# A change to a kernel

A Trainium2 kernel in raw Bass. Each change is traced through the code before it is run; then its result is given, and at the end why.

## The inputs

From the reference program:

~~~python
kernel_name = 'mk_gnn_ffn_d1_gnn_r8_7a94a8'
_drawn_inputs = setup_inputs
def setup_inputs(seed: int=0):
    np.random.seed(seed)
    _w = jnp.asarray
    def _rec_inputs():
        import jax
        import jax.numpy as jnp
        _gk = jax.random.key(seed)
        x = -0.0003713 + 1 * jax.random.normal(jax.random.fold_in(_gk, 1), (6250, 256), jnp.float32)
        src = jax.random.randint(jax.random.fold_in(_gk, 2), (100000,), 0, 6250, jnp.int32)
        dst = jnp.minimum((6250 * jax.random.uniform(jax.random.fold_in(_gk, 3), (100000,)) ** 2.0).astype(jnp.int32), 49999)
        _o = jnp.argsort(dst, stable=True)
        src = src[_o]
        dst = dst[_o]
        return (x, src, dst)
    x, src, dst = _rec_inputs()
    def _L0_gnn_setup():
        import jax, jax.numpy as jnp
        import numpy as np
        N, E, D_IN, D_OUT = (6250, 200000, 256, 256)
        key = jax.random.key(seed)
        k1, k2, k3, k4, k5, k6 = jax.random.split(key, 6)
        x = jax.random.normal(k1, (N, D_IN), dtype=jnp.float32)
        edge_index = jax.random.randint(k2, (2, E), 0, N, dtype=jnp.int64)
        s = 1.0 / np.sqrt(D_IN)
        W1 = jax.random.uniform(k3, (D_OUT, D_IN), minval=-s, maxval=s, dtype=jnp.float32)
        b1 = jax.random.uniform(k4, (D_OUT,), minval=-s, maxval=s, dtype=jnp.float32)
        W2 = jax.random.uniform(k5, (D_OUT, D_IN), minval=-s, maxval=s, dtype=jnp.float32)
        b2 = jax.random.uniform(k6, (D_OUT,), minval=-s, maxval=s, dtype=jnp.float32)
        return {'x': x, 'W1': W1, 'b1': b1, 'W2': W2, 'b2': b2, 'edge_index': edge_index}
    _L0_gnn_all = _L0_gnn_setup()
    _L0_gnn_in = {k: v for k, v in _L0_gnn_all.items() if k in ('W1', 'b1', 'W2', 'b2')}
    del _L0_gnn_all
    def _L0_ffn_setup():
        import jax, jax.numpy as jnp
        import numpy as np
        B, S, D, H, E, K = (8, 1024, 256, 1024, 8, 2)
        key = jax.random.key(seed)
        ks = jax.random.split(key, 7)
        s_in = 1.0 / np.sqrt(D)
        s_hid = 1.0 / np.sqrt(H)
        return {'x': jax.random.normal(ks[0], (B, S, D), dtype=jnp.float32), 'Wg': jax.random.uniform(ks[1], (E, D), jnp.float32, -s_in, s_in), 'bg': jax.random.uniform(ks[2], (E,), jnp.float32, -s_in, s_in), 'W1': jax.random.uniform(ks[3], (E, H, D), jnp.float32, -s_in, s_in), 'b1': jax.random.uniform(ks[4], (E, H), jnp.float32, -s_in, s_in), 'W2': jax.random.uniform(ks[5], (E, D, H), jnp.float32, -s_hid, s_hid), 'b2': jax.random.uniform(ks[6], (E, D), jnp.float32, -s_hid, s_hid)}
    _L0_ffn_all = _L0_ffn_setup()
    _L0_ffn_in = {k: v for k, v in _L0_ffn_all.items() if k in ('Wg', 'bg', 'W1', 'b1', 'W2', 'b2')}
    del _L0_ffn_all
    return {'x': x, 'src': src, 'dst': dst, 'L0_gnn_W1': _L0_gnn_in['W1'], 'L0_gnn_b1': _L0_gnn_in['b1'], 'L0_gnn_W2': _L0_gnn_in['W2'], 'L0_gnn_b2': _L0_gnn_in['b2'], 'L0_ffn_Wg': _L0_ffn_in['Wg'], 'L0_ffn_bg': _L0_ffn_in['bg'], 'L0_ffn_W1': _L0_ffn_in['W1'], 'L0_ffn_b1': _L0_ffn_in['b1'], 'L0_ffn_W2': _L0_ffn_in['W2'], 'L0_ffn_b2': _L0_ffn_in['b2']}
def setup_inputs(seed=0):
    import zlib
    import numpy as np
    out = dict(_drawn_inputs(seed))
    spreads = {}
    factors = {'L0_ffn_b1': 6.405, 'L0_ffn_b2': 5.036}
    for name, (base, spread) in spreads.items():
        noise = np.random.default_rng([zlib.crc32(name.encode()), seed]).standard_normal(out[name].shape)
        drawn = base * np.exp(spread * noise) if base else spread * noise
        out[name] = jnp.asarray(drawn.astype(out[name].dtype))
    for name, factor in factors.items():
        out[name] = (out[name] * factor).astype(out[name].dtype)
    return out
~~~

## The kernel

This version passes the check below. Parts that the changes do not touch are left out, as marked.

~~~python
from contextlib import ExitStack
import concourse.bass as bass
from concourse import mybir
ALU = mybir.AluOpType
ACT = mybir.ActivationFunctionType
AX = mybir.AxisListType
F32 = mybir.dt.float32
F16 = mybir.dt.float16
I32 = mybir.dt.int32
U16 = mybir.dt.uint16
ENG = mybir.EngineType
P = 128
N = 6250
D = 256
DK = D // P
H = 1024
HB = H // P
E = 8
K = 2
EDGES = 100000
NT = -(-N // P)
TAIL = N - (NT - 1) * P
U = 7
NB = NT // U
NP = NT * P
W = D + 1
EPS = 1e-5
EP = 125
EC = EDGES // EP
COLS = [229, 278, 293]
def most_blocks(n, buckets, size):
    return (n + buckets * (size - 1)) // size
R = 16
CH = [-(-most_blocks(EP * c, NT, P) // R) * R for c in COLS]
CH0 = [sum(CH[:g]) for g in range(len(CH))]
NCH = sum(CH)
CMAX, CHMAX = max(COLS), max(CH)
PER = [32, 24, 20]
RB = 13
RT = -(-NT // RB)
LOOPED = [c // p * p for c, p in zip(COLS, PER)]
NPS = 4
T = 256
TT = T // P
TILES = most_blocks(K * N, E, T)
TILES += TILES % 2
SLOTS = TILES * T
SC = SLOTS // P
RING = 4
COLS_E = K * NT
PER_E = 12
class Count:
    def __init__(self):
        self.at = 0
        self.k = 0
    def enter(self, i, per, first=0):
        self.before, self.per = self.at + self.k, per
        self.at, self.k = self.before + (i - first) * per, 0
    def leave(self, trips):
        assert self.k == self.per
        self.at, self.k = self.before + trips * self.per, 0
    def value(self):
        return self.at + self.k
    def up(self):
        self.k += 1
        return self.value()
def gnn_moe(nc, x, src, dst, gw1t, gw2t, gb1, gb2, wgt, bg, w1, b1, w2, b2, out):
    ytab = nc.dram_tensor("ytab", [NP, D], F32, kind="Internal").ap()
    xtab = nc.dram_tensor("xtab", [NP, D], F32, kind="Internal").ap()
    ztab = nc.dram_tensor("ztab", [K * N + SLOTS, D], F32, kind="Internal").ap()
    with ExitStack() as ctx:
        def sb(name, shape, dt=F32):
            return ctx.enter_context(nc.sbuf_tensor(name, shape, dt))
        def sem(name):
            return ctx.enter_context(nc.semaphore(name))
        bank = [ctx.enter_context(nc.psum_tensor(f"bank{i}", [P, 512], F32)) for i in range(8)]
        ident = sb("ident", [P, P])
        ones = sb("ones", [P, P])
        before = sb("before", [P, P])
        iota = sb("iota", [P, P])
        iota_q = sb("iota_q", [P, P], F16)
# ... lines 82 to 86 left out
        agg = sb("agg", [P, NT * W])
        agg3 = agg[:, :].rearrange("p (t w) -> p t w", w=W)
        xn = sb("xn", [P, U, D])
        xnT = sb("xnT", [P, U, D])
        yout = sb("yout", [P, U, D])
# ... lines 92 to 100 left out
        rowidx = sb("rowidx", [P, NCH], I32)
        minus = sb("minus", [P, NCH])
        offs = sb("offs", [1, NCH], I32)
        stage = sb("stage", [P, R], I32)
        away = sb("away", [P, 2, P])
        onehot = sb("onehot", [P, NPS, P])
        tot = sb("tot", [P, NT])
        nbuck = sb("nbuck", [P, 4])
        nbuck_i = sb("nbuck_i", [P, 2], I32)
        diag = sb("diag", [P, NT])
        base = sb("base", [P, len(COLS), RT * RB])
        ge = sb("ge", [P, CHMAX])
        zeros = sb("zeros", [P, CMAX], F16)
# ... lines 114 to 120 left out
        texp = sb("texp", [1, TILES], I32)
# ... lines 122 to 125 left out
        def take(n, dt=F32):
            a = room[0]
            room[0] += n
            assert room[0] <= 10752
            v = arena[:, a:a + n]
            return v if dt is F32 else v.bitcast(dt)
        rows = take(R * W).rearrange("p (r w) -> p r w", w=W)
        src_i, dst_i = take(EC, I32), take(EC, I32)
        blk16 = take(EC // 2, F16)
        val1, val2 = take(EC), take(EC)
        pos, pos_c, pos_q = take(CMAX), take(CMAX), take(CMAX)
        tmp_i = take(EC, I32)
        inb = take(U * (CMAX + CMAX % 2) // 2, U16).rearrange("p (u c) -> p u c", u=U)
        room[0] = 0
        score = take(NT * E).rearrange("p (t e) -> p t e", e=E)
        sel = [take(NT * E).rearrange("p (t e) -> p t e", e=E) for _ in range(3)]
        cum = take(E * NT).rearrange("p (e t) -> p e t", t=NT)
        prod = take(NT * E).rearrange("p (t e) -> p t e", e=E)
        top = take(K * NT).rearrange("p (k t) -> p k t", k=K)
# ... lines 145 to 157 left out
        xgT = xnT[:, 0:4, :].rearrange("p (b k) n -> p b k n", b=2)
        ysb = yout[:, 0:4, :].rearrange("p (b n) d -> p b n d", b=2)
        z = [w1b.rearrange("p b k h -> p b (k h)")[:, :, 0:U * D].rearrange("p b (u d) -> p b u d", d=D),
             w2b.rearrange("p b k d -> p b (k d)")[:, :, 0:U * D].rearrange("p b (u d) -> p b u d", d=D)]
        G = range(len(COLS))
        s_const, s_tail0, s_x, s_edge, s_w = (sem(n) for n in ("consts", "tail_zeroed", "x_in", "edges_in", "weights_in"))
        s_prep = sem("values_ready")
        s_tot = [sem(f"totals{g}") for g in G] + [sem("totals_e")]
        s_nb = [sem(f"counted{g}") for g in G] + [sem("counted_e")]
        s_nch = [sem(f"rounded{g}") for g in G] + [sem("rounded_e")]
        s_sc = [sem(f"starts{g}") for g in G] + [sem("starts_e")]
        s_dg = [sem(f"spread{g}") for g in G] + [sem("spread_e")]
        s_bs = [sem(f"bases{g}") for g in G] + [sem("bases_e")]
        s_qc = [sem(f"onehots{g}") for g in G] + [sem("onehots_e")]
        s_val = [sem(f"scaled{g}") for g in G] + [sem("scaled_e")]
# ... lines 173 to 181 left out
        s_gate, s_gadd, s_texp = sem("gates_done"), sem("gates_read"), sem("tile_experts")
# ... lines 183 to 196 left out
        def aggregate(eng, trip, begin, ranks=None, placed=lambda g: None):
            for g in G:
                begin(g)
                lo, hi = CH0[g] // R, (CH0[g] + CH[g]) // R
                if g == 0:
                    trip(0, True)
                    lo = 1
                if g + 1 < len(COLS):
                    if ranks:
                        ranks(g + 1, lo, RT)
                    else:
                        with eng.Fori(lo, lo + RT) as i:
                            trip(i, False)
                    lo += RT
                    trip(lo, False, g + 1, 0, True)
                    m = LOOPED[g + 1] // PER[g + 1]
                    with eng.Fori(1, m) as t:
                        trip(lo + t, False, g + 1, t, False)
                    trip(lo + m, False, g + 1, m, False)
                    lo += m + 1
                    placed(g + 1)
                if lo < hi:
                    with eng.Fori(lo, hi) as i:
                        trip(i, False)
        def shared(g, u):
            return g > 0 and u % 2 == 1
        def token_columns(eng, column):
            for u in range(PER_E):
                column(0, u, True)
            with eng.Fori(1, COLS_E // PER_E) as t:
                for u in range(PER_E):
                    column(t, u, False)
            for u in range(COLS_E % PER_E):
                column(COLS_E // PER_E, u, False)
        def columns_of(g, t, r, parts):
            k = min(PER[g], COLS[g] - t * PER[g]) if isinstance(t, int) else PER[g]
            return range(r * k // parts, (r + 1) * k // parts)
        block = ctx.enter_context(nc.Block())
        @block.sync
        def _(sp):
# ... lines 237 to 292 left out
            for i in range(NB):
# ... lines 294 to 297 left out
                if full < U:
                    a += full * P
                    sp.dma_start(out[a:N, :], node[0:TAIL, NT - 1, :]).then_inc(s_out, 16)
            sp.wait_ge(s_out, 16 * (NB + 1))
        @block.gpsimd
        def _(pool):
            pool.memset(node[:, NT - 1, :], 0.0).then_inc(s_tail0, 1)
            pool.memset(ones[:, :], 1.0).then_inc(s_const, 1)
            pool.iota(iota[:, :], pattern=[[1, P]], base=0, channel_multiplier=0, allow_small_or_imprecise_dtypes=True).then_inc(s_const, 1)
            pool.iota(iota_q[:, :], pattern=[[1, P]], base=0, channel_multiplier=0, allow_small_or_imprecise_dtypes=True).then_inc(s_const, 1)
            pool.iota(iota_c[:, :], pattern=[[1, CHMAX]], base=0, channel_multiplier=0, allow_small_or_imprecise_dtypes=True).then_inc(s_const, 1)
            pool.iota(part[:, :], pattern=[[1, 1]], base=0, channel_multiplier=1, allow_small_or_imprecise_dtypes=True).then_inc(s_const, 1)
            pool.memset(zero16[:, :], 0.0).then_inc(s_const, 1)
            pool.memset(eps[:, :], EPS).then_inc(s_const, 1)
            pool.wait_ge(s_const, 7)
            pool.affine_select(out=ident[:, :], in_=ones[:, :], compare_op=ALU.is_equal, fill=0.0, base=0,
                               pattern=[[-1, P]], channel_multiplier=1).then_inc(s_const, 1)
            pool.affine_select(out=before[:, :], in_=ones[:, :], compare_op=ALU.is_gt, fill=0.0, base=0,
                               pattern=[[1, P]], channel_multiplier=-1).then_inc(s_const, 1)
            pool.iota(down[:, :], pattern=[[-1, E]], base=E, channel_multiplier=0, allow_small_or_imprecise_dtypes=True).then_inc(s_const, 1)
            pool.memset(agg[:, :], 0.0).then_inc(s_const, 1)
            pool.memset(rows[:, :, D:W], 1.0).then_inc(s_const, 1)
            pool.memset(zeros[:, :], 0.0).then_inc(s_const, 1)
            pool.memset(base[:, :, :], 0.0).then_inc(s_const, 1)
            pool.wait_ge(s_w, 16 * 6)
            pool.tensor_tensor(gb[:, 0], gb[:, 0], gb[:, 1], ALU.add).then_inc(s_const, 1)
            pool.wait_ge(s_const, 15)
            with pool.Fori(0, NB) as i:
                pool.wait_ge(s_xn, i * U + U)
                pool.tensor_tensor(node[:, bass.ds(i * U, U), :], node[:, bass.ds(i * U, U), :],
                                   gb[:, 0:1, :].to_broadcast([P, U, D]), ALU.add).then_inc(s_bias, 1)
            pool.wait_ge(s_yst, 16 * NB)
            def gathers(i, first):
                for h in range(2):
                    if not first:
                        pool.wait_ge(s_agg, (i - 1) * R + (h + 1) * (R // 2))
                    pool.tensor_copy(stage[:, h * (R // 2):(h + 1) * (R // 2)],
                                     rowidx[:, bass.ds(i * R + h * (R // 2), R // 2)]).then_inc(s_stage, 1)
                    pool.wait_ge(s_stage, i * 2 + h + 1)
                    pool.sem_inc(s_pass)
                    for r in range(h * (R // 2), (h + 1) * (R // 2)):
                        pool.indirect_dma_start(out=rows[:, r, 0:D], out_offset=None, in_=ytab[:, :],
                                                in_offset=bass.IndirectOffsetOnAxis(ap=stage[:, r:r + 1], axis=0)).then_inc(s_row[r], 16)
# ... lines 341 to 348 left out
            for u in range(U):
                pool.wait_ge(s_xst[u], 16 * NB)
            pool.wait_ge(s_tr2, NT)
            def fetch(j, b, wait):
                pool.wait_ge(s_gst, j + 1)
                if wait:
                    pool.wait_ge(s_ft, j - 1)
                pool.sem_inc(s_pass)
                for n in range(TT):
                    pool.indirect_dma_start(out=xg[:, b, n, :], out_offset=None, in_=xtab[:, :],
                                            in_offset=bass.IndirectOffsetOnAxis(ap=gstage[:, b, n:n + 1], axis=0)).then_inc(s_g2[b], 16)
            def deliver(j, b):
                pool.wait_ge(s_sst, j + 1)
                pool.wait_ge(s_fo, j + 1)
                pool.sem_inc(s_pass)
                for n in range(TT):
                    pool.indirect_dma_start(out=ztab[:, :], out_offset=bass.IndirectOffsetOnAxis(ap=sstage[:, b, n:n + 1], axis=0),
                                            in_=ysb[:, b, n, :], in_offset=None).then_inc(s_sc2[b], 16)
# ... lines 367 to 375 left out
        def _(act):
            act.wait_ge(s_const, 7)
            def moments(s_pass1, s_pass2, s_done):
                for s_sq in (s_pass1, s_pass2):
                    with act.Fori(0, NB) as i:
                        for u in range(U):
                            t = bass.ds(i * U + u, 1)
                            row = node[:, t, :].rearrange("p a d -> p (a d)")
                            if s_sq is s_pass1:
                                act.activation(xn[:, u, :], row, ACT.Copy, accum_out=total[:, t]).then_inc(s_sq, 1)
                            else:
                                act.activation(xn[:, u, :], row, ACT.Square, bias=less_mean[:, t], accum_out=square[:, t]).then_inc(s_sq, 1)
                        act.wait_ge(s_sq, i * U + U)
                    if s_sq is s_pass1:
                        act.activation(less_mean[:, :], total[:, :], ACT.Copy, scale=-1.0 / D).then_inc(s_pass1, 1)
                        act.wait_ge(s_pass1, NT + 1)
                act.activation(std[:, :], square[:, :], ACT.Sqrt, bias=eps[:, 0:1], scale=1.0 / D).then_inc(s_done, 1)
            act.wait_ge(s_x, 16 * 5)
            moments(s_mv[0], s_mv[1], s_std)
            def scaled(g, c, u, lanes, values, first):
                act.wait_ge(s_qc[g], 2 * c + 1)
                if not (first and u < RING):
                    act.wait_ge(s_pl[g], c - RING + 1)
                k = u % RING
                for which in range(2 if shared(g, u) else 1):
                    ins = act.activation(val[0:lanes, k, which, :], ohq[0:lanes, k, :], ACT.Copy, scale=values[which])
                ins.then_inc(s_val[g], 1)
            def column(g, t, u, first):
                c = t * PER[g] + u
                at = bass.ds(c + sum(COLS[:g]), 1)
                scaled(g, c, u, EP, (val1[0:EP, at], val2[0:EP, at]), first)
            def last_columns(g):
                for c in range(LOOPED[g], COLS[g]):
                    column(g, 0, c, False)
            def linear_out(i, first):
                for u in range(U + 1):
                    if u < U:
                        act.wait_ge(s_tr, i * U + u + 1)
                        act.activation(xnT[:, u, :], bank[u % 2][:, 0:D], ACT.Copy).then_inc(s_xT, 1)
                    if u > 0:
                        act.wait_ge(s_mm, i * U + u)
                        if u == 1 and not first:
                            act.wait_ge(s_yst, i * 16)
                        act.activation(yout[:, u - 1, :], bank[6 + (u - 1) % 2][:, 0:D], ACT.Copy).then_inc(s_y, 1)
                    for k in columns_of(0, i, u, U + 1):
                        column(0, i, k, first)
# ... lines 422 to 453 left out
            def gate_transposes(i):
                for u in range(U):
                    act.wait_ge(s_tr2, i * U + u + 1)
                    act.activation(xnT[:, u, :], bank[u % 2][:, 0:D], ACT.Copy).then_inc(s_xT2, 1)
# ... lines 458 to 465 left out
            def token_column(t, u, first):
                one = bass.ds(t * PER_E + u, 1)
                scaled(g, t * PER_E + u, u, P, (tok_v1[:, one], tok_v2[:, one]), first)
            token_columns(act, token_column)
            act.wait_ge(s_route, 1)
            def gstaging(j, b, wait):
                if wait:
                    act.wait_ge(s_ft, j - 1)
                act.activation(gstage[:, b], gidx[:, bass.ds(j * TT, TT)], ACT.Copy).then_inc(s_gst, 1)
            def relu(j, b, first):
                if first:
                    act.activation(sstage[:, b], sidx[:, j * TT:(j + 1) * TT], ACT.Copy).then_inc(s_sst, 1)
                else:
                    act.wait_ge(s_sc2[b], (i_half[0]) * 16 * TT)
                    act.activation(sstage[:, b], sidx[:, bass.ds(j * TT, TT)], ACT.Copy).then_inc(s_sst, 1)
                act.wait_ge(s_w1[b], (i_half[0] + 1) * 32)
                for m in range(HB):
                    act.wait_ge(s_fh, j * HB + m + 1)
                    if not (first and j == 0) and m == 0:
                        act.wait_ge(s_fy, j)
                    act.activation(hT[:, m, :], bank[1 + m % 4][:, 0:T], ACT.Relu, bias=b1b[:, b, m:m + 1]).then_inc(s_fr, 1)
            i_half = [0]
            for j in range(2):
# ... lines 489 to 496 left out
                    gstaging(i * 2 + b + 2, b, True)
            i_half[0] = TILES // 2 - 1
            for b in range(2):
                relu(TILES - 2 + b, b, False)
        @block.tensor
        def _(pe):
            pe.wait_ge(s_const, 15)
            def transposes(i, u, s_in, s_done, s_free):
                pe.wait_ge(s_in, i * U + u + 1)
                back = 1 if u == 0 else 3 if u == 1 else 2
                if not (isinstance(i, int) and u < 2):
                    pe.wait_ge(s_free, i * U + u - back + 1)
                for k in range(DK):
                    mm = pe.transpose(bank[u % 2][:, k * P:(k + 1) * P], xn[:, u, k * P:(k + 1) * P], ident[:, :])
                mm.then_inc(s_done, 1)
            def bucket_sums(g, lanes, nb):
                pe.wait_ge(s_tot[g], NB if g < len(CH) else 1)
                pe.matmul(bank[6][0:nb, 0:1], tot[0:lanes, 0:nb], ones[0:lanes, 0:1], start=True, stop=True).then_inc(s_nb[g], 1)
                pe.wait_ge(s_nch[g], 1)
                pe.matmul(bank[6][0:nb, 0:1], before[0:nb, 0:nb], nbuck[0:nb, 1:2], start=True, stop=True).then_inc(s_sc[g], 1)
                pe.wait_ge(s_dg[g], 1)
                pe.matmul(bank[6][0:lanes, 0:nb], before[0:lanes, 0:lanes], tot[0:lanes, 0:nb], start=True, stop=False)
                pe.matmul(bank[6][0:lanes, 0:nb], ones[0:nb, 0:lanes], diag[0:nb, 0:nb], start=False, stop=True)
                n = CH[g] if g < len(CH) else TILES
                pe.matmul(bank[7][0:1, 0:n], ones[0:nb, 0:1], ge[0:nb, 0:n], start=True, stop=True).then_inc(s_bs[g], 1)
            def place_ends(g, lanes, n, start):
                for v in range(2):
                    mm = pe.matmul(bank[4 + v][:, 0:n], zero16[0:lanes, :], iota_c[0:lanes, 0:n], start=start, stop=not start)
                if not start:
                    mm.then_inc(s_pl[g], 1)
            def place(g, lanes, c, u, n):
                pe.wait_ge(s_qc[g], 2 * c + 2)
                pe.wait_ge(s_val[g], c + 1)
                for v in range(2):
                    mm = pe.matmul(bank[4 + v][:, 0:n], val[0:lanes, u % RING, v, :], ohc[0:lanes, u % RING, 0:n],
                                   start=False, stop=False, skip_group_check=True)
                mm.then_inc(s_pl[g], 1)
            for g in G:
                bucket_sums(g, EP, NT)
            place_ends(0, EP, CH[0], True)
            def linear(i):
                for u in range(U + 1):
                    if u < U:
                        transposes(i, u, s_xn, s_tr, s_xT)
                    if u > 0:
                        m = u - 1
                        pe.wait_ge(s_xT, i * U + m + 1)
                        back = 1 if m == 0 else 3 if m == 1 else 2
                        if not (isinstance(i, int) and m < 2):
                            pe.wait_ge(s_y, i * U + m - back + 1)
                            pe.wait_ge(s_add, i * U + m - back + 1)
                        for half, b in enumerate((2, 6)):
                            for k in range(DK):
                                mm = pe.matmul(bank[b + m % 2][:, 0:D], xnT[:, m, k * P:(k + 1) * P], gw[:, half, k, :],
                                               start=(k == 0), stop=(k == DK - 1))
                        mm.then_inc(s_mm, 1)
                    for k in columns_of(0, i, u, U + 1):
                        place(0, EP, i * PER[0] + k, k, CH[0])
# ... lines 555 to 599 left out
            def turn(j, b, half, first):
                pe.wait_ge(s_g2[b], (half + 1) * 16 * TT)
                if not first:
                    pe.wait_ge(s_fx, j)
                for k in range(DK):
                    for n in range(TT):
                        mm = pe.transpose(bank[0][:, k * T + n * P:k * T + (n + 1) * P], xg[:, b, n, k * P:(k + 1) * P], ident[:, :])
                mm.then_inc(s_ft, 1)
            def hidden(j, b, half):
                pe.wait_ge(s_fx, j + 1)
                pe.wait_ge(s_w1[b], (half + 1) * 32)
                for m in range(HB):
                    if not (isinstance(j, int) and j == 0 and m < 4):
                        pe.wait_ge(s_fr, j * HB + m - 3)
                    for k in range(DK):
                        mm = pe.matmul(bank[1 + m % 4][:, 0:T], w1b[:, b, k, m * P:(m + 1) * P], xgT[:, b, k, :],
                                       start=(k == 0), stop=(k == DK - 1))
                    mm.then_inc(s_fh, 1)
            def output(j, b, half, first):
                pe.wait_ge(s_w2[b], (half + 1) * 32)
                if not first:
                    pe.wait_ge(s_fo, j - 1)
                for n in range(TT):
                    for m in range(HB):
                        if n == 0:
                            pe.wait_ge(s_fr, j * HB + m + 1)
                        mm = pe.matmul(bank[5 + b][:, n * D:(n + 1) * D], hT[:, m, n * P:(n + 1) * P], w2b[:, b, m, :],
                                       start=(m == 0), stop=(m == HB - 1))
                mm.then_inc(s_fy, 1)
# ... lines 629 to 648 left out
        def _(v):
            n = Count()
            def step(ins):
                ins.then_inc(s_v, 1)
                v.wait_ge(s_v, n.up())
            v.wait_ge(s_edge, 32)
            v.wait_ge(s_const, 15)
            s_, d_, t_ = src_i[0:EP, :], dst_i[0:EP, :], tmp_i[0:EP, :]
            step(v.tensor_scalar(t_, s_, 7, None, ALU.logical_shift_right))
            step(v.tensor_copy(blk16[0:EP, :], t_))
            step(v.tensor_scalar(t_, s_, P - 1, None, ALU.bitwise_and))
            step(v.tensor_scalar(s_, d_, 7, 7, ALU.bitwise_and, ALU.logical_shift_left))
            step(v.tensor_tensor(val2[0:EP, :], t_, s_, ALU.add))
            step(v.tensor_scalar(t_, d_, 3, None, ALU.logical_shift_right))
            v.tensor_scalar(val1[0:EP, :], t_, 1.0, None, ALU.add).then_inc(s_prep, 1)
            def bucket_starts(g, lanes, nb, size, shift):
                v.wait_ge(s_nb[g], 1)
                step(v.tensor_scalar(nbuck_i[0:nb, 0:1], bank[6][0:nb, 0:1], float(size - 1), None, ALU.add))
                step(v.tensor_scalar(nbuck_i[0:nb, 1:2], nbuck_i[0:nb, 0:1], shift, None, ALU.logical_shift_right))
                v.tensor_copy(nbuck[0:nb, 1:2], nbuck_i[0:nb, 1:2]).then_inc(s_nch[g], 1)
                v.wait_ge(s_sc[g], 1)
                step(v.tensor_copy(nbuck[0:nb, 2:3], bank[6][0:nb, 0:1]))
                v.tensor_scalar(diag[0:nb, 0:nb], ident[0:nb, 0:nb], nbuck[0:nb, 2:3], float(size), ALU.mult, ALU.mult)
                m = CH[g] if g < len(CH) else TILES
                v.tensor_scalar(ge[0:nb, 0:m], iota_c[0:nb, 0:m], nbuck[0:nb, 2:3], None, ALU.is_ge).then_inc(s_dg[g], 1)
                v.wait_ge(s_bs[g], 1)
                step(v.tensor_scalar(base[0:lanes, g % len(CH), 0:nb], bank[6][0:lanes, 0:nb], -1.0, None, ALU.add))
            def totals(g):
                c0, C = sum(COLS[:g]), COLS[g]
                with v.Fori(0, NB) as i:
                    for u in range(U):
                        ins = v.tensor_scalar(inb[0:EP, u, 0:C], blk16[0:EP, c0:c0 + C], iota[0:EP, bass.ds(i * U + u, 1)], None,
                                              ALU.is_equal, ALU.add, accum_out=tot[0:EP, bass.ds(i * U + u, 1)])
                    ins.then_inc(s_tot[g], 1)
                    v.wait_ge(s_tot[g], i + 1)
                bucket_starts(g, EP, NT, P, 7)
                step(v.tensor_scalar(offs[0:1, CH0[g]:CH0[g] + CH[g]], bank[7][0:1, 0:CH[g]], -1.0, float(W), ALU.add, ALU.mult))
            def ranks(g, i):
                c0, C = sum(COLS[:g]), COLS[g]
                began = n.value()
                done = {}
                def part_of(r):
                    if r < RB:
                        v.wait_ge(s_v, done["copied", r - 3] if r > 2 else began)
                        v.tensor_scalar(inb[0:EP, r % 3, 0:C], blk16[0:EP, c0:c0 + C], iota[0:EP, bass.ds(i * RB + r, 1)], None,
                                        ALU.is_equal).then_inc(s_v, 1)
                        done["compared", r] = n.up()
                    if 2 <= r < RB + 2:
                        u = r - 2
                        v.wait_ge(s_v, done["scanned", u])
                        v.sem_inc(s_pass)
                        v.copy_predicated(pos[0:EP, 0:C], inb[0:EP, u % 3, 0:C], bank[6 + u % 2][0:EP, 0:C]).then_inc(s_v, 1)
                        done["copied", u] = n.up()
                    if 1 <= r < RB + 1:
                        u = r - 1
                        v.wait_ge(s_v, done["copied", u - 2] if u > 1 else done["compared", u])
                        v.tensor_tensor_scan(bank[6 + u % 2][0:EP, 0:C], inb[0:EP, u % 3, 0:C], zeros[0:EP, 0:C],
                                             base[0:EP, g, bass.ds(i * RB + u, 1)], ALU.add, ALU.add).then_inc(s_v, 1)
                        done["scanned", u] = n.up()
                return part_of
            def positions(g):
                C = COLS[g]
                v.wait_ge(s_v, n.value())
                ti = tmp_i[0:EP, 0:C]
                step(v.tensor_copy(got_i[0:EP, 0:C], pos[0:EP, 0:C]))
                step(v.tensor_scalar(ti, got_i[0:EP, 0:C], 7, None, ALU.logical_shift_right))
                step(v.tensor_copy(pos_c[0:EP, 0:C], ti))
                step(v.tensor_scalar(ti, got_i[0:EP, 0:C], P - 1, None, ALU.bitwise_and))
                step(v.tensor_copy(pos_q[0:EP, 0:C], ti))
            got_i = got[:, 5, :]
            def onehots(g, lanes, c, u, m, q, cc, value, first):
                if not (first and u < RING):
                    v.wait_ge(s_pl[g], c - RING + 1)
                    v.wait_ge(s_val[g], c - RING + 1)
                k = u % RING
                v.tensor_scalar(ohq[0:lanes, k, :], iota_q[0:lanes, :], q, None, ALU.is_equal).then_inc(s_qc[g], 1)
                if not shared(g, u):
                    v.tensor_scalar(val[0:lanes, k, 1, :], iota_q[0:lanes, :], q, value, ALU.is_equal, ALU.mult)
                v.tensor_scalar(ohc[0:lanes, k, 0:m], iota_c[0:lanes, 0:m], cc, None, ALU.is_equal).then_inc(s_qc[g], 1)
            def column(g, t, u, first):
                c = t * PER[g] + u
                one, at = bass.ds(c, 1), bass.ds(c + sum(COLS[:g]), 1)
                onehots(g, EP, c, u, CH[g], pos_q[0:EP, one], pos_c[0:EP, one], val2[0:EP, at], first)
            def last_columns(g):
                for c in range(LOOPED[g], COLS[g]):
                    column(g, 0, c, False)
            def edge_tables(g):
                v.wait_ge(s_pl[g], COLS[g] + 1)
                a, m = CH0[g], CH[g]
                w = [got[:, k, 0:m] for k in range(5)]
                step(v.tensor_scalar(w[0], bank[4][:, 0:m], -1.0, None, ALU.add))
                step(v.tensor_copy(w[1], bank[5][:, 0:m]))
                step(v.tensor_scalar(w[2], w[1], 7, None, ALU.logical_shift_right))
                step(v.tensor_scalar(w[3], w[1], P - 1, None, ALU.bitwise_and))
                step(v.scalar_tensor_tensor(out=w[4], in0=w[0], scalar=8.0, in1=w[2], op0=ALU.mult, op1=ALU.add))
                v.tensor_scalar(rowidx[:, a:a + m], w[4], 0.0, None, ALU.max)
                step(v.tensor_scalar(w[1], w[0], 0.0, 1000.0, ALU.is_lt, ALU.mult))
                v.tensor_tensor(minus[:, a:a + m], w[1], w[3], ALU.subtract).then_inc(s_tab, 1)
            def normalise(i, u, s_free, first, s_done):
                if not first:
                    v.wait_ge(s_free, (i - 1) * U + u + 1)
                t = bass.ds(i * U + u, 1)
                v.tensor_scalar(xn[:, u, :], node[:, t, :].rearrange("p a d -> p (a d)"), less_mean[:, t],
                                rstd[:, t], ALU.add, ALU.mult).then_inc(s_done, 1)
            for g in G:
                totals(g)
            with v.Fori(0, RT) as i:
                n.enter(i, 3 * RB)
                part_of = ranks(0, i)
                for r in range(RB + 2):
                    part_of(r)
            n.leave(RT)
            positions(0)
            v.wait_ge(s_std, 1)
            step(v.reciprocal(rstd[:, :], std[:, :]))
            def self_add(i, u):
                v.wait_ge(s_mm, i * U + u + 1)
                v.wait_ge(s_bias, i + 1)
                t = node[:, bass.ds(i * U + u, 1), :].rearrange("p a d -> p (a d)")
                v.tensor_tensor(t, t, bank[2 + u % 2][:, 0:D], ALU.add).then_inc(s_add, 1)
            for u in range(U):
                normalise(0, u, s_tr, True, s_xn)
            def linear_in(i, first, last):
                for u in range(-1, U):
                    for k in columns_of(0, i, u + 1, U + 1):
                        column(0, i, k, first)
                    if u >= 0:
                        self_add(i, u)
                        if not last:
                            normalise(i + 1, u, s_tr, False, s_xn)
# ... lines 779 to 785 left out
            def sums(i, first, g=None, t=None, first_t=False, beside=None):
                _, at = nc.values_load_multi_w_load_instructions(
                    offs[0:1, bass.ds(i * R, R)], engines=[ENG.DVE], min_val=0, max_val=(NT - 1) * W,
                    skip_runtime_bounds_check_because="a count of at most NT - 1 blocks, times W")
                def columns(r):
                    for u in columns_of(g, t, r, R):
                        column(g, t, u, first_t)
                beside = columns if g is not None else beside or (lambda r: None)
                beside(0)
                for r in range(R):
                    c = i * R + r
                    if r + 1 < R:
                        beside(r + 1)
                    v.wait_ge(s_agg, c + 1)
                    if not (first and r == 0):
                        v.wait_ge(s_sum, c)
                    a = agg[:, bass.ds(at[r], W)]
                    v.tensor_tensor(a, a, bank[r % NPS][:, 0:W], ALU.add).then_inc(s_sum, 1)
            def ranks_beside(g, lo, trips):
                with v.Fori(0, trips) as t:
                    n.enter(t, 3 * RB)
                    sums(t + lo, False, beside=ranks(g, t))
                n.leave(trips)
                positions(g)
            aggregate(v, sums, lambda g: None, ranks_beside, edge_tables)
            v.wait_ge(s_sum, NCH)
            step(v.tensor_scalar(rcnt[:, :], agg3[:, :, D], 1.0, None, ALU.max))
            step(v.reciprocal(rcnt[:, :], rcnt[:, :]))
            def h_rows(i):
                for u in range(U):
                    t = bass.ds(i * U + u, 1)
                    h = node[:, t, :].rearrange("p a d -> p (a d)")
                    v.scalar_tensor_tensor(out=h, in0=agg3[:, t, 0:D].rearrange("p a d -> p (a d)"), scalar=rcnt[:, t], in1=h,
                                           op0=ALU.mult, op1=ALU.add, accum_out=total[:, t]).then_inc(s_h, 1)
            def normed(i, first):
                v.wait_ge(s_std2, i + 1)
                v.reciprocal(rstd[:, bass.ds(i * U, U)], std[:, bass.ds(i * U, U)]).then_inc(s_rs2, 1)
                v.wait_ge(s_rs2, i + 1)
                for u in range(U):
                    if not first:
                        v.wait_ge(s_xst[u], i * 16)
                    normalise(i, u, s_tr2, first, s_xn2)
            def scores(i):
                v.wait_ge(s_gate, i * U + U)
                v.tensor_tensor(score[:, bass.ds(i * U, U), :], bank[2][:, 0:U * E].rearrange("p (u e) -> p u e", e=E),
                                gate_b[:, :].rearrange("p (a e) -> p a e", a=1).to_broadcast([P, U, E]), ALU.add).then_inc(s_gadd, 1)
            h_rows(0)
            h_rows(1)
# ... lines 834 to 840 left out
            scores(NB - 1)
            v.wait_ge(s_gadd, NB)
            def all_experts(a):
                return a.rearrange("p (t a) -> p t a", a=1).to_broadcast([P, NT, E])
# ... lines 845 to 853 left out
            v.tensor_tensor(top[:, 1], top[:, 1], top[:, 0], ALU.subtract).then_inc(s_dif, 1)
            step(v.tensor_scalar(vcol[:, 0:1], part[:, :], float(TAIL), None, ALU.is_lt))
            for k in range(K):
                step(v.tensor_scalar(sel[k][:, NT - 1, :], sel[k][:, NT - 1, :], vcol[:, 0:1], None, ALU.mult))
            step(v.tensor_tensor(sel[K], sel[0], sel[1], ALU.add))
            g = len(COLS)
            v.tensor_reduce(tot[:, 0:E], sel[K].rearrange("p t e -> p e t"), AX.X, ALU.add).then_inc(s_tot[g], 1)
            bucket_starts(g, P, E, T, 8)
            v.tensor_scalar(texp[0:1, :], bank[7][0:1, 0:TILES], -1.0, None, ALU.add).then_inc(s_texp, 1)
            for e in range(E):
                ins = v.tensor_tensor_scan(cum[:, e, :], sel[K][:, :, e], zeros[:, 0:NT], base[:, 0, e:e + 1], ALU.add, ALU.add)
            step(ins)
            for k in range(K):
                step(v.tensor_tensor(prod, sel[k], cum.rearrange("p e t -> p t e"), ALU.mult))
                step(v.tensor_reduce(tokpos[:, :, k], prod, AX.X, ALU.add))
# ... lines 869 to 892 left out
            def token_column(t, u, first):
                c = t * PER_E + u
                one = bass.ds(c, 1)
                onehots(g, P, c, u, SC, tok_q[:, one], tok_c[:, one], tok_v2[:, one], first)
# ... lines 897 to 908 left out
            def copy_xT(j, b, first):
                v.wait_ge(s_ft, j + 1)
                if not first:
                    v.wait_ge(s_fh, (j - 1) * HB)
                v.tensor_copy(xgT[:, b].rearrange("p k n -> p (k n)"), bank[0][:, :]).then_inc(s_fx, 1)
            def copy_out(j, b, half, first):
                v.wait_ge(s_fy, j + 1)
                v.wait_ge(s_w2[b], (half + 1) * 32)
                if not first:
                    v.wait_ge(s_sc2[b], half * 16 * TT)
                v.tensor_tensor(ysb[:, b], bank[5 + b][:, :].rearrange("p (n d) -> p n d", d=D),
                                b2b[:, b:b + 1, :].to_broadcast([P, TT, D]), ALU.add).then_inc(s_fo, 1)
# ... lines 921 to 945 left out
def kernel(**inputs):
# ... lines 947 to 962 left out
    args = [nc.dram_tensor(f"in_{k}", v.shape, mybir.dt.from_np(v.dtype), kind="ExternalInput").ap() for k, v in arrays.items()]
    o = nc.dram_tensor("out_0", (N, D), F32, kind="ExternalOutput").ap()
# ... lines 965 to 968 left out
~~~

## The check

Each version is built for the chip and then run in the instruction-level simulator with its race detector on. The run must end, and the outputs must be finite and agree with the reference within bounds. A version can fail by a data race, a semaphore race, a deadlock, NaN or inf, wrong values, a read of memory that it has not written, or a refusal by the build. The simulator fills memory that was never written with NaN and refuses most reads of bytes that still belong to an earlier tile.

## Change 1, to the kernel above

~~~diff
--- before.py
+++ after.py
@@ -104,7 +104,7 @@
         stage = sb("stage", [P, R], I32)
         away = sb("away", [P, 2, P])
         onehot = sb("onehot", [P, NPS, P])
-        tot = sb("tot", [P, NT])
+        tot = sb("tot", [P, len(COLS), NT])
         nbuck = sb("nbuck", [P, 4])
         nbuck_i = sb("nbuck_i", [P, 2], I32)
         diag = sb("diag", [P, NT])
@@ -135,6 +135,7 @@
         val1, val2 = take(EC), take(EC)
         pos, pos_c, pos_q = take(CMAX), take(CMAX), take(CMAX)
         tmp_i = take(EC, I32)
+        inb_pool = yout.bitcast(F16).rearrange("p u d -> p (u d)")[:, 0:U * CMAX].rearrange("p (u c) -> p u c", u=U)
         inb = take(U * (CMAX + CMAX % 2) // 2, U16).rearrange("p (u c) -> p u c", u=U)
         room[0] = 0
         score = take(NT * E).rearrange("p (t e) -> p t e", e=E)
@@ -161,8 +162,9 @@
              w2b.rearrange("p b k d -> p b (k d)")[:, :, 0:U * D].rearrange("p b (u d) -> p b u d", d=D)]
         G = range(len(COLS))
         s_const, s_tail0, s_x, s_edge, s_w = (sem(n) for n in ("consts", "tail_zeroed", "x_in", "edges_in", "weights_in"))
-        s_prep = sem("values_ready")
+        s_blk, s_prep = sem("blocks_ready"), sem("values_ready")
         s_tot = [sem(f"totals{g}") for g in G] + [sem("totals_e")]
+        s_cmp = [sem(f"compared{g}") for g in G]
         s_nb = [sem(f"counted{g}") for g in G] + [sem("counted_e")]
         s_nch = [sem(f"rounded{g}") for g in G] + [sem("rounded_e")]
         s_sc = [sem(f"starts{g}") for g in G] + [sem("starts_e")]
@@ -315,10 +317,25 @@
             pool.affine_select(out=before[:, :], in_=ones[:, :], compare_op=ALU.is_gt, fill=0.0, base=0,
                                pattern=[[1, P]], channel_multiplier=-1).then_inc(s_const, 1)
             pool.iota(down[:, :], pattern=[[-1, E]], base=E, channel_multiplier=0, allow_small_or_imprecise_dtypes=True).then_inc(s_const, 1)
-            pool.memset(agg[:, :], 0.0).then_inc(s_const, 1)
-            pool.memset(rows[:, :, D:W], 1.0).then_inc(s_const, 1)
             pool.memset(zeros[:, :], 0.0).then_inc(s_const, 1)
             pool.memset(base[:, :, :], 0.0).then_inc(s_const, 1)
+            pool.wait_ge(s_blk, 1)
+            pool.wait_ge(s_const, 12)
+            def compare(g, i, first):
+                c0, C = sum(COLS[:g]), COLS[g]
+                for u in range(U):
+                    if not first:
+                        pool.wait_ge(s_tot[g], (i - 1) * U + u + 1)
+                    elif g > 1:
+                        pool.wait_ge(s_tot[g - 1], (NB - 1) * U + u + 1)
+                    pool.tensor_tensor(inb_pool[0:EP, u, 0:C], blk16[0:EP, c0:c0 + C],
+                                       iota_q[0:EP, bass.ds(i * U + u, 1)].to_broadcast([EP, C]), ALU.is_equal).then_inc(s_cmp[g], 1)
+            for g in G[1:]:
+                compare(g, 0, True)
+                with pool.Fori(1, NB) as i:
+                    compare(g, i, False)
+            pool.memset(rows[:, :, D:W], 1.0).then_inc(s_const, 1)
+            pool.memset(agg[:, :], 0.0).then_inc(s_const, 1)
             pool.wait_ge(s_w, 16 * 6)
             pool.tensor_tensor(gb[:, 0], gb[:, 0], gb[:, 1], ALU.add).then_inc(s_const, 1)
             pool.wait_ge(s_const, 15)
@@ -392,6 +409,12 @@
                 act.activation(std[:, :], square[:, :], ACT.Sqrt, bias=eps[:, 0:1], scale=1.0 / D).then_inc(s_done, 1)
             act.wait_ge(s_x, 16 * 5)
             moments(s_mv[0], s_mv[1], s_std)
+            for g in G[1:]:
+                with act.Fori(0, NB) as i:
+                    for u in range(U):
+                        act.wait_ge(s_cmp[g], i * U + u + 1)
+                        act.activation(xnT.rearrange("p u d -> p (u d)")[0:EP, 0:COLS[g]], inb_pool[0:EP, u, 0:COLS[g]], ACT.Copy,
+                                       accum_out=tot[0:EP, g, bass.ds(i * U + u, 1)]).then_inc(s_tot[g], 1)
             def scaled(g, c, u, lanes, values, first):
                 act.wait_ge(s_qc[g], 2 * c + 1)
                 if not (first and u < RING):
@@ -500,7 +523,7 @@
                 relu(TILES - 2 + b, b, False)
         @block.tensor
         def _(pe):
-            pe.wait_ge(s_const, 15)
+            pe.wait_ge(s_const, 12)
             def transposes(i, u, s_in, s_done, s_free):
                 pe.wait_ge(s_in, i * U + u + 1)
                 back = 1 if u == 0 else 3 if u == 1 else 2
@@ -510,15 +533,15 @@
                     mm = pe.transpose(bank[u % 2][:, k * P:(k + 1) * P], xn[:, u, k * P:(k + 1) * P], ident[:, :])
                 mm.then_inc(s_done, 1)
             def bucket_sums(g, lanes, nb):
-                pe.wait_ge(s_tot[g], NB if g < len(CH) else 1)
-                pe.matmul(bank[6][0:nb, 0:1], tot[0:lanes, 0:nb], ones[0:lanes, 0:1], start=True, stop=True).then_inc(s_nb[g], 1)
+                pe.wait_ge(s_tot[g], NB if g == 0 else NT if g < len(CH) else 1)
+                pe.matmul(bank[2][0:nb, 0:1], tot[0:lanes, g % len(CH), 0:nb], ones[0:lanes, 0:1], start=True, stop=True).then_inc(s_nb[g], 1)
                 pe.wait_ge(s_nch[g], 1)
-                pe.matmul(bank[6][0:nb, 0:1], before[0:nb, 0:nb], nbuck[0:nb, 1:2], start=True, stop=True).then_inc(s_sc[g], 1)
+                pe.matmul(bank[2][0:nb, 0:1], before[0:nb, 0:nb], nbuck[0:nb, 1:2], start=True, stop=True).then_inc(s_sc[g], 1)
                 pe.wait_ge(s_dg[g], 1)
-                pe.matmul(bank[6][0:lanes, 0:nb], before[0:lanes, 0:lanes], tot[0:lanes, 0:nb], start=True, stop=False)
-                pe.matmul(bank[6][0:lanes, 0:nb], ones[0:nb, 0:lanes], diag[0:nb, 0:nb], start=False, stop=True)
+                pe.matmul(bank[2][0:lanes, 0:nb], before[0:lanes, 0:lanes], tot[0:lanes, g % len(CH), 0:nb], start=True, stop=False)
+                pe.matmul(bank[2][0:lanes, 0:nb], ones[0:nb, 0:lanes], diag[0:nb, 0:nb], start=False, stop=True)
                 n = CH[g] if g < len(CH) else TILES
-                pe.matmul(bank[7][0:1, 0:n], ones[0:nb, 0:1], ge[0:nb, 0:n], start=True, stop=True).then_inc(s_bs[g], 1)
+                pe.matmul(bank[3][0:1, 0:n], ones[0:nb, 0:1], ge[0:nb, 0:n], start=True, stop=True).then_inc(s_bs[g], 1)
             def place_ends(g, lanes, n, start):
                 for v in range(2):
                     mm = pe.matmul(bank[4 + v][:, 0:n], zero16[0:lanes, :], iota_c[0:lanes, 0:n], start=start, stop=not start)
@@ -534,6 +557,7 @@
             for g in G:
                 bucket_sums(g, EP, NT)
             place_ends(0, EP, CH[0], True)
+            pe.wait_ge(s_const, 15)
             def linear(i):
                 for u in range(U + 1):
                     if u < U:
@@ -652,10 +676,11 @@
                 ins.then_inc(s_v, 1)
                 v.wait_ge(s_v, n.up())
             v.wait_ge(s_edge, 32)
-            v.wait_ge(s_const, 15)
+            v.wait_ge(s_const, 12)
             s_, d_, t_ = src_i[0:EP, :], dst_i[0:EP, :], tmp_i[0:EP, :]
             step(v.tensor_scalar(t_, s_, 7, None, ALU.logical_shift_right))
-            step(v.tensor_copy(blk16[0:EP, :], t_))
+            v.tensor_copy(blk16[0:EP, :], t_).then_inc(s_blk, 1)
+            v.wait_ge(s_blk, 1)
             step(v.tensor_scalar(t_, s_, P - 1, None, ALU.bitwise_and))
             step(v.tensor_scalar(s_, d_, 7, 7, ALU.bitwise_and, ALU.logical_shift_left))
             step(v.tensor_tensor(val2[0:EP, :], t_, s_, ALU.add))
@@ -663,26 +688,19 @@
             v.tensor_scalar(val1[0:EP, :], t_, 1.0, None, ALU.add).then_inc(s_prep, 1)
             def bucket_starts(g, lanes, nb, size, shift):
                 v.wait_ge(s_nb[g], 1)
-                step(v.tensor_scalar(nbuck_i[0:nb, 0:1], bank[6][0:nb, 0:1], float(size - 1), None, ALU.add))
+                step(v.tensor_scalar(nbuck_i[0:nb, 0:1], bank[2][0:nb, 0:1], float(size - 1), None, ALU.add))
                 step(v.tensor_scalar(nbuck_i[0:nb, 1:2], nbuck_i[0:nb, 0:1], shift, None, ALU.logical_shift_right))
                 v.tensor_copy(nbuck[0:nb, 1:2], nbuck_i[0:nb, 1:2]).then_inc(s_nch[g], 1)
                 v.wait_ge(s_sc[g], 1)
-                step(v.tensor_copy(nbuck[0:nb, 2:3], bank[6][0:nb, 0:1]))
+                step(v.tensor_copy(nbuck[0:nb, 2:3], bank[2][0:nb, 0:1]))
                 v.tensor_scalar(diag[0:nb, 0:nb], ident[0:nb, 0:nb], nbuck[0:nb, 2:3], float(size), ALU.mult, ALU.mult)
                 m = CH[g] if g < len(CH) else TILES
                 v.tensor_scalar(ge[0:nb, 0:m], iota_c[0:nb, 0:m], nbuck[0:nb, 2:3], None, ALU.is_ge).then_inc(s_dg[g], 1)
                 v.wait_ge(s_bs[g], 1)
-                step(v.tensor_scalar(base[0:lanes, g % len(CH), 0:nb], bank[6][0:lanes, 0:nb], -1.0, None, ALU.add))
-            def totals(g):
-                c0, C = sum(COLS[:g]), COLS[g]
-                with v.Fori(0, NB) as i:
-                    for u in range(U):
-                        ins = v.tensor_scalar(inb[0:EP, u, 0:C], blk16[0:EP, c0:c0 + C], iota[0:EP, bass.ds(i * U + u, 1)], None,
-                                              ALU.is_equal, ALU.add, accum_out=tot[0:EP, bass.ds(i * U + u, 1)])
-                    ins.then_inc(s_tot[g], 1)
-                    v.wait_ge(s_tot[g], i + 1)
+                step(v.tensor_scalar(base[0:lanes, g % len(CH), 0:nb], bank[2][0:lanes, 0:nb], -1.0, None, ALU.add))
+            def group_starts(g):
                 bucket_starts(g, EP, NT, P, 7)
-                step(v.tensor_scalar(offs[0:1, CH0[g]:CH0[g] + CH[g]], bank[7][0:1, 0:CH[g]], -1.0, float(W), ALU.add, ALU.mult))
+                step(v.tensor_scalar(offs[0:1, CH0[g]:CH0[g] + CH[g]], bank[3][0:1, 0:CH[g]], -1.0, float(W), ALU.add, ALU.mult))
             def ranks(g, i):
                 c0, C = sum(COLS[:g]), COLS[g]
                 began = n.value()
@@ -750,8 +768,13 @@
                 t = bass.ds(i * U + u, 1)
                 v.tensor_scalar(xn[:, u, :], node[:, t, :].rearrange("p a d -> p (a d)"), less_mean[:, t],
                                 rstd[:, t], ALU.add, ALU.mult).then_inc(s_done, 1)
-            for g in G:
-                totals(g)
+            with v.Fori(0, NB) as i:
+                for u in range(U):
+                    ins = v.tensor_scalar(inb[0:EP, u, 0:COLS[0]], blk16[0:EP, 0:COLS[0]], iota[0:EP, bass.ds(i * U + u, 1)], None,
+                                          ALU.is_equal, ALU.add, accum_out=tot[0:EP, 0, bass.ds(i * U + u, 1)])
+                ins.then_inc(s_tot[0], 1)
+                v.wait_ge(s_tot[0], i + 1)
+            group_starts(0)
             with v.Fori(0, RT) as i:
                 n.enter(i, 3 * RB)
                 part_of = ranks(0, i)
@@ -759,6 +782,8 @@
                     part_of(r)
             n.leave(RT)
             positions(0)
+            for g in G[1:]:
+                group_starts(g)
             v.wait_ge(s_std, 1)
             step(v.reciprocal(rstd[:, :], std[:, :]))
             def self_add(i, u):
@@ -807,6 +832,7 @@
                     sums(t + lo, False, beside=ranks(g, t))
                 n.leave(trips)
                 positions(g)
+            v.wait_ge(s_const, 15)
             aggregate(v, sums, lambda g: None, ranks_beside, edge_tables)
             v.wait_ge(s_sum, NCH)
             step(v.tensor_scalar(rcnt[:, :], agg3[:, :, D], 1.0, None, ALU.max))
@@ -857,9 +883,9 @@
                 step(v.tensor_scalar(sel[k][:, NT - 1, :], sel[k][:, NT - 1, :], vcol[:, 0:1], None, ALU.mult))
             step(v.tensor_tensor(sel[K], sel[0], sel[1], ALU.add))
             g = len(COLS)
-            v.tensor_reduce(tot[:, 0:E], sel[K].rearrange("p t e -> p e t"), AX.X, ALU.add).then_inc(s_tot[g], 1)
+            v.tensor_reduce(tot[:, 0, 0:E], sel[K].rearrange("p t e -> p e t"), AX.X, ALU.add).then_inc(s_tot[g], 1)
             bucket_starts(g, P, E, T, 8)
-            v.tensor_scalar(texp[0:1, :], bank[7][0:1, 0:TILES], -1.0, None, ALU.add).then_inc(s_texp, 1)
+            v.tensor_scalar(texp[0:1, :], bank[3][0:1, 0:TILES], -1.0, None, ALU.add).then_inc(s_texp, 1)
             for e in range(E):
                 ins = v.tensor_tensor_scan(cum[:, e, :], sel[K][:, :, e], zeros[:, 0:NT], base[:, 0, e:e + 1], ALU.add, ALU.add)
             step(ins)
~~~

### Trace

1. The diff, hunk by hunk.
- `tot` becomes `[P, len(COLS), NT]`, so each group has its own row of totals.
- `inb_pool` is a new F16 view of `yout`, laid out as 7 x 293 elements.
- Semaphores `s_blk` and `s_cmp[g]` are new.
- Pool: `zeros` and `base` move ahead of `rows` and `agg`. New `compare` loops run for g = 1, 2 between them.
- ACT: new loops sum the compares into `tot[0:EP, g, ...]`, with their main output into `xnT`, and increment `s_tot[g]`.
- PE: the opening wait drops from 15 to 12, and a wait for 15 follows `place_ends`. `bucket_sums` moves from banks 6/7 to banks 2/3 and waits `s_tot` for 7, 49, 49 and 1.
- DVE: the opening wait is 12, and `s_blk` is raised after `blk16`. `bucket_starts` and `group_starts` read banks 2/3, and `totals` is split. Group 0 is still counted on DVE, `group_starts(1)` and `(2)` run after `positions(0)`, and a wait for 15 precedes `aggregate`.
- Last group: `tot[:, 0, 0:E]` and bank 3 for `texp`.

2. `s_const` counts. The first memsets and iotas (ones, iota, iota_q, iota_c, part, zero16, eps) give 7. Then ident 8, before 9, down 10, zeros 11, base 12. Pool itself holds at `pool.wait_ge(s_const, 12)` before later increments, so 12 means exactly these. `rows`, `agg` and `gb` bring it to 15. DVE's printed early work needs iota, ident, iota_c, zeros and base, all within 12. PE's early work needs ones, before, zero16 and iota_c, also within 12. DVE's additions into `agg` come after `v.wait_ge(s_const, 15)`. The counts agree.

3. Does the view fit? One row of `yout` is 7*256*4 = 7168 bytes, or 3584 F16 elements; 7*293 = 2051 are taken. ACT writes `yout` itself in `linear_out`, after reading every compare in its own stream, each through `s_cmp`. Sync's use of `yout` comes after `s_y`, as far as the prints show. `tot` grows by 392 bytes per partition; the total cannot be formed from the printed lines.

4. Can the chain Pool, ACT, PE, DVE lock? `s_blk` needs `s_edge` and `s_const` 12, and Pool has raised 12 before waiting on `s_blk`. Pool g=1, i=0 has no slot wait. For i=1, u=0 it waits `s_tot[1] >= 1`, which ACT raises after compare 0. At i=6, u=6 it waits for 42, and ACT needs only `s_cmp[1]` 42 for that. For g=2, i=0, u=0 it waits `s_tot[1] >= 43`, and u=6 for 49; ACT reaches 49. ACT's `moments` depend on `s_x` and the tail memset, issued first on Pool. PE group 0 is served by DVE. PE group 1 waits 49 from ACT, then `s_nch[1]` from DVE, which arrives after `ranks` and `positions(0)`. The `ranks` need nothing from PE. No cycle appears.

5. Operands of the compare: `blk16` F16, `iota_q` F16 broadcast along the free axis, output F16 in SBUF. Pool touches no PSUM. Block numbers up to 48 are exact in F16. `blk16` has no printed later writer. The legality looks fine.

6. The banks. During `ranks(0)`, DVE scans into `bank[6 + u % 2]`, while PE's group 1 matmuls go to banks 2/3. The move of banks closes that pair.

7. Now banks 2/3 between consecutive groups. Is PE's first matmul of group g+1 ordered after DVE's last read for group g? The lines for group 0:
- PE writes `bank[2][0:lanes, 0:nb]`, then the bank 3 matmul raises `s_bs[0]`.
- DVE waits `s_bs[0]`, then reads: `step(v.tensor_scalar(base[0:lanes, g % len(CH), 0:nb], bank[2][0:lanes, 0:nb], -1.0, ...))`.
- PE, straight after, runs `bucket_sums(1)`: `pe.wait_ge(s_tot[1], NT)`, then `pe.matmul(bank[2][0:nb, 0:1], tot[...], ones[...], start=True, ...)`.
Before the change, `s_tot[1]` was raised by DVE in `totals(1)`, which follows `totals(0)` with its `step` waits; that carried the order. The removed block took this with it. Now `s_tot[1]` comes from ACT after `s_cmp[1]`, which Pool raises after `s_blk`. `s_blk` precedes DVE's group 0 counting. Nothing in that chain follows the `base` read.

8. Could another wait close it? `pe.wait_ge(s_nch[g], 1)` for g=1 does follow DVE's group 0 reads, but it stands after the first matmul. `s_v`, raised by the `base` step, is not waited on in PE's printed `bucket_sums`, and the loop `for g in G: bucket_sums(g, EP, NT)` is printed whole. So the write of partitions 0..48, column 0 of bank 2 and the read of partitions 0..124, columns 0..48 overlap in bytes and have no order. The Trainium skill's PSUM page says two engines on one bank and quadrant at once raise a collision, and asks for a semaphore by bank.

9. Group 1 to group 2 has the same gap: after `s_bs[1]`, PE waits only `s_tot[2] >= 49` from ACT and overwrites column 0 of bank 2, while DVE reads it for `base[.., 1, ..]`. Because DVE arrives here only after `ranks(0)`, ACT may well have finished group 2, in which case the write lands right beside the read. Bank 3 is safe: the later matmul into it follows `s_dg[g+1]`, which DVE raises after the `offs` read.

10. From group 2 into `linear`: PE's bank 2 matmul waits `s_xT`, which follows `s_tr` and `s_xn`, raised by DVE after `group_starts(2)`. Ordered. In the last group `s_tot[3]` comes from DVE after `scores`, also ordered.

11. ACT's discard output: successive activations write the same `xnT[0:EP, 0:COLS[g]]` bytes. Through Pool, compare i*7+u is ordered only after activation (i-1)*7+u. Adjacent writes rest on ACT's strict FIFO queue, whereas `moments` rotates over seven slots with a wait each trip. These values are never read, so this is at most a second unordered pair.

12. Weighing. The gap of steps 7 to 9 is structural: on every schedule no semaphore orders DVE's `base` read against PE's next write of `bank[2]`. Values may still come out right if ACT is slow, but an order checker should flag the pair. No deadlock or unwritten read precedes it. The forecast is a data race on PSUM bank 2 between `bucket_sums(g + 1)` and `bucket_starts(g)`.

Verdict before the run: it fails with a data race (chance of passing: 7 in 100).

### Result

The version was refused by the build.

~~~text
AssertionError: tensor_tensor on nc.gpsimd: is_equal with in0 dt.float16, in1 dt.float16 and out dt.float16 has no Pool-engine datapath: with a floating-point out the Pool engine runs only pow, or add, subtract and mult on floating-point inputs (neuron-cc: NCC_IBIR766 "the Pool engine only supports pow/add/subtract/mult for float TensorTensor", or NCC_IXCG966 / NCC_IXCG083 when in0 is a 32- or 64-bit integer); use nc.vector.tensor_tensor
  line 991, in kernel: gnn_moe(nc, *args, o)
  line 304, in gnn_moe: @block.gpsimd
  line 334, in _: compare(g, 0, True)
  line 331, in compare: pool.tensor_tensor(inb_pool[0:EP, u, 0:C], blk16[0:EP, c0:c0 + C],
~~~

## Trying a fix

The message refuses `is_equal` on `nc.gpsimd` when both inputs and the output are float16; it stops at line 331, reached from `compare(g, 0, True)` at line 334. The change introduced that operation, and step 5 passed it. With a floating-point output the message allows `subtract` and `mult` there. A repair must still count equal block numbers: for the integer difference d, Relu(1 - d*d) is 1 at d = 0 and otherwise 0. Pool can form d*d, and ACT can apply Relu while it sums. Two order gaps must close too. Steps 7 to 9 leave the `bank[2]` read for `base` unordered before PE's next group, so DVE must signal PE. Step 11 leaves ACT's discarded outputs in `xnT` unordered, so ACT must wait on `s_tot[g]`.

~~~diff
--- before.py
+++ after.py
@@ -164,4 +164,5 @@
         s_const, s_tail0, s_x, s_edge, s_w = (sem(n) for n in ("consts", "tail_zeroed", "x_in", "edges_in", "weights_in"))
         s_blk, s_prep = sem("blocks_ready"), sem("values_ready")
+        s_begun = sem("group_begun")
         s_tot = [sem(f"totals{g}") for g in G] + [sem("totals_e")]
         s_cmp = [sem(f"compared{g}") for g in G]
@@ -330,5 +331,9 @@
                         pool.wait_ge(s_tot[g - 1], (NB - 1) * U + u + 1)
                     pool.tensor_tensor(inb_pool[0:EP, u, 0:C], blk16[0:EP, c0:c0 + C],
-                                       iota_q[0:EP, bass.ds(i * U + u, 1)].to_broadcast([EP, C]), ALU.is_equal).then_inc(s_cmp[g], 1)
+                                       iota_q[0:EP, bass.ds(i * U + u, 1)].to_broadcast([EP, C]), ALU.subtract).then_inc(s_cmp[g], 1)
+                    pool.wait_ge(s_cmp[g], 2 * (i * U + u) + 1)
+                    pool.tensor_tensor(inb_pool[0:EP, u, 0:C], inb_pool[0:EP, u, 0:C],
+                                       inb_pool[0:EP, u, 0:C], ALU.mult).then_inc(s_cmp[g], 1)
+                    pool.wait_ge(s_cmp[g], 2 * (i * U + u) + 2)
             for g in G[1:]:
                 compare(g, 0, True)
@@ -413,7 +418,9 @@
                 with act.Fori(0, NB) as i:
                     for u in range(U):
-                        act.wait_ge(s_cmp[g], i * U + u + 1)
-                        act.activation(xnT.rearrange("p u d -> p (u d)")[0:EP, 0:COLS[g]], inb_pool[0:EP, u, 0:COLS[g]], ACT.Copy,
+                        act.wait_ge(s_cmp[g], 2 * (i * U + u) + 2)
+                        act.activation(xnT.rearrange("p u d -> p (u d)")[0:EP, 0:COLS[g]], inb_pool[0:EP, u, 0:COLS[g]], ACT.Relu,
+                                       bias=ones[0:EP, 0:1], scale=-1.0,
                                        accum_out=tot[0:EP, g, bass.ds(i * U + u, 1)]).then_inc(s_tot[g], 1)
+                        act.wait_ge(s_tot[g], i * U + u + 1)
             def scaled(g, c, u, lanes, values, first):
                 act.wait_ge(s_qc[g], 2 * c + 1)
@@ -535,4 +542,6 @@
             def bucket_sums(g, lanes, nb):
                 pe.wait_ge(s_tot[g], NB if g == 0 else NT if g < len(CH) else 1)
+                if 0 < g < len(CH):
+                    pe.wait_ge(s_begun, g)
                 pe.matmul(bank[2][0:nb, 0:1], tot[0:lanes, g % len(CH), 0:nb], ones[0:lanes, 0:1], start=True, stop=True).then_inc(s_nb[g], 1)
                 pe.wait_ge(s_nch[g], 1)
@@ -701,5 +710,6 @@
             def group_starts(g):
                 bucket_starts(g, EP, NT, P, 7)
-                step(v.tensor_scalar(offs[0:1, CH0[g]:CH0[g] + CH[g]], bank[3][0:1, 0:CH[g]], -1.0, float(W), ALU.add, ALU.mult))
+                v.tensor_scalar(offs[0:1, CH0[g]:CH0[g] + CH[g]], bank[3][0:1, 0:CH[g]], -1.0, float(W), ALU.add, ALU.mult).then_inc(s_begun, 1)
+                v.wait_ge(s_begun, g + 1)
             def ranks(g, i):
                 c0, C = sum(COLS[:g]), COLS[g]
~~~

Pool now uses only the named float operations. Differences up to 48 are exact in float16, and a rounded square above 2048 still gives Relu zero. Each slot raises `s_cmp[g]` twice, and ACT waits for the even count. `s_begun` orders the `base` and `offs` reads before PE's next group, without a cycle. The remaining risk is a second build rule for the broadcast or the views, or an ordering in a part left out. Chance of passing: 70 in 100.

The patched version passed the check.

The run confirms that the build accepts the new Pool operations and that the patched version passes the simulated check; it was not run on a chip. The patch cures the refusal but gives up part of the change: Pool forms squared distances and ACT decides equality. ACT also waits for each sum to finish, and Pool for each difference and each product, before its next instruction. Neither `s_begun` nor the waits on `s_tot[g]` were tested alone, so the run does not prove that each is needed.

## Why change 1 failed

The rule comes from the build's message: a Pool `tensor_tensor` with a floating-point output has only pow, or add, subtract and mult on floating-point inputs. An equality test is outside that list, whatever its semaphores. Before the change, `totals` ran the test on DVE as `v.tensor_scalar` with `ALU.is_equal` and `accum_out`, so no Pool `tensor_tensor` had to compare.

The trace in hindsight. Step 5 went wrong. It listed formats, space and exactness, then said "The legality looks fine" without asking whether Pool has `ALU.is_equal` for a floating-point output. The printed code gave a cue: the other printed Pool `tensor_tensor` calls, on `gb` and `node`, use `ALU.add`, while the printed equality tests on tensor values stood on `v.tensor_scalar`. The cue is not the rule, which had to be known from the compiler.

Steps 7 to 9 named a missing order on `bank[2]` between DVE's `base` read and PE's next `bucket_sums`. Their reading of the printed waits holds, but that race was never run: the failing version built no program, and the patched version orders the pair through `s_begun`. The repeated `xnT` write of step 11 is ordered there too, by a wait on `s_tot[g]` after each activation. Step 12 ranked the race first, although a build refusal precedes any run.

To carry over. When an elementwise instruction moves to Pool as a `tensor_tensor`, check the operation together with the input and output dtypes against what that engine's `tensor_tensor` accepts, before tracing semaphores. Here `is_equal` with an F16 output was refused, while subtract and mult with F16 inputs and an F16 output built.
